# A change to a kernel

A Trainium2 kernel in Tile for eight cores. Each change is traced through the code before it is run; then its result is given, and at the end why.

## The inputs

From the reference program:

~~~python
kernel_name = 'mk_adaln_d1_jaxref_r8_64adff'
~~~

The reference program's inputs, by name, type and shape, before any split over the cores:

~~~text
L0_attn_x: bfloat16 [4, 512, 256]
L0_attn_B: bfloat16 [128, 256]
L0_attn_C: bfloat16 [256, 128]
L0_attn_D: bfloat16 [256]
L0_ffn_gate_w: bfloat16 [8, 256]
L0_ffn_w1: bfloat16 [8, 512, 256]
L0_ffn_w2: bfloat16 [8, 256, 512]
L0_ffn_w3: bfloat16 [8, 512, 256]
L0_c: bfloat16 [4, 256]
L0_wmod: bfloat16 [256, 1536]
~~~

## The kernel

This version passes the check below.

~~~python
from contextlib import ExitStack
from concourse import mybir
import concourse.bass as bass
from concourse.libnrt import PhysicalAddress, get_dma_mask_from_physical, logical_to_physical_core_id
ACT = mybir.ActivationFunctionType
ALU = mybir.AluOpType
AX = mybir.AxisListType
ENG = mybir.EngineType
BF = mybir.dt.bfloat16
F32 = mybir.dt.float32
U32 = mybir.dt.uint32
I32 = mybir.dt.int32
CAP = 96
ORDER = """
gE P0_0 P0_1 G0a P1_0 gA P1_1 P3_0 xe0aA G0b P3_1 xe0bA den xe0bD kp1 P2_1 P2_0 kp2 U1_1 G1 si_1 xe0aD most U1_0
rden U3_0 kp3 xe1D gS kp4 xe1A G2 sm si_0 U1_2 xe2D U1_3 xe2A gt ac_0 si_3 cw gM si_2 id0 G3 id1 U3_2 U3_1 xe3D ac_1
ac_2 PT_6 xe3A pt_6 U1_4 PT_1 PT_2 PT_0 U3_3 load ac_3 pt_1 pt_2 DN_1 si_4 cs_1 DN_2 cs_2 yb_1 U3_4 pt_0 C_1 PT_4
yb_2 C_2 ac_4 PT_3 pt_3 DN_3 pt_4 U1_6 cs_0 si_6 DN_0 cs_6 cs_3 yb_3 C_3 cs_4 DN_4 U1_5 yb_0 U3_5 yb_4 C_4 si_5 ac_5
PT_7 U1_7 PT_5 U3_6 pt_7 U3_7 si_7 pt_5 ac_6 cs_7 cs_5 DN_5 ac_7 DN_6 yb_5 DN_7 yb_6 C_5 C_0 yb_7 C_6 C_7
"""
GROUPS = [list(range(8))]
def input_shard_spec():
    return {
        "L0_attn_x": (("core_a", "core_b"), "hbm", None),
        "L0_c": (("core_a", "core_b"), None),
    }
def route(arm):
    rank = arm.logical % 8
    base = arm.logical - rank
    phys = [logical_to_physical_core_id(base + r, arm.node_id_4, trn_type="TRN2") for r in range(8)]
    assert phys[rank] == arm.pa.phys, (arm, phys)
    masks = [get_dma_mask_from_physical(p, phys[0]) for p in phys]
    total = sum(bin(m).count("1") for m in masks)
    to0 = PhysicalAddress.from_phys(phys[0], node_id=arm.node_id_4)
    return rank, to0, masks[rank], total
def kernel(tc, ins, outs):
    nc = tc.nc
    x, c = ins["L0_attn_x"], ins["L0_c"]
    Bw, Cw, Dw = ins["L0_attn_B"], ins["L0_attn_C"], ins["L0_attn_D"]
    gw, wmod = ins["L0_ffn_gate_w"], ins["L0_wmod"]
    w1, w2, w3 = ins["L0_ffn_w1"], ins["L0_ffn_w2"], ins["L0_ffn_w3"]
    out = outs[0]
    PE, DVE, SC, POOL, SP = nc.tensor, nc.vector, nc.scalar, nc.gpsimd, nc.sync
    with ExitStack() as es:
        sb = es.enter_context(tc.sbuf_pool(name="sb", bufs=1))
        wk = es.enter_context(tc.sbuf_pool(name="wk", bufs=8))
        ov = es.enter_context(tc.sbuf_pool(name="ov", bufs=2))
        pg = es.enter_context(tc.psum_pool(name="pg", bufs=3))
        pb = es.enter_context(tc.psum_pool(name="pb", bufs=4))
        po = es.enter_context(tc.psum_pool(name="po", bufs=1))
        es.enter_context(tc.manual_schedule())
        def tile(shape, dt, name):
            return sb.tile(shape, dt, name=name)
        def gbank(shape, dt, name):
            return pg.tile(shape, dt, name=name, tag="g")
        def bbank(shape, dt, name):
            return pb.tile(shape, dt, name=name, tag="b")
        def obank(shape, dt, name):
            return po.tile(shape, dt, name=name, tag="o")
        xs = tile([128, 2, 256], BF, "xs")
        cr = tile([2, 128], BF, "cr")
        wa = tile([128, 2, 768], BF, "wa")
        wb = tile([128, 2, 512], BF, "wb")
        gbw = tile([128, 2, 256], BF, "gbw")
        Bn = tile([128, 256], BF, "Bn")
        Cn = tile([128, 2, 128], BF, "Cn")
        gn = tile([9, 256], BF, "gn")
        W1 = [tile([128, 2, 2560], BF, "W1_0"), tile([128, 2, 1536], BF, "W1_1")]
        W3 = [tile([128, 2, 2560], BF, "W3_0"), tile([128, 2, 1536], BF, "W3_1")]
        W2 = [tile([128, 4, 1280], BF, "W2_0"), tile([128, 4, 512], BF, "W2_1"), tile([128, 4, 256], BF, "W2_2")]
        def place(W, firsts, e):
            n = max(m for m, f in enumerate(firsts) if f <= e)
            return W[n], e - firsts[n]
        def up_w(W, e, hb, j):
            w, k = place(W, (0, 5), e)
            return w[:, hb, k * 512 + j * 128:k * 512 + (j + 1) * 128]
        def down_w(e, j):
            w, k = place(W2, (0, 5, 7), e)
            return w[:, j, k * 256:(k + 1) * 256]
        wmv = wmod[:, :].rearrange("(k p) n -> p k n", p=128)
        w1f = w1[:, :, :].rearrange("e i h -> (e i) h")
        w3f = w3[:, :, :].rearrange("e i h -> (e i) h")
        w2f = w2[:, :, :].rearrange("e h i -> (e h) i")
        warm = tile([128, 512], BF, "warm")
        dummy = tile([128, 1], BF, "dummy")
        DVE.memset(warm[:], 0.0)
        SC.activation(dummy[:], warm[:, 0:1], ACT.Silu)
        SP.dma_start(out=xs[:], in_=x[0].rearrange("(t p) d -> p t d", p=128))
        SP.dma_start(out=wa[:, 0], in_=wmv[:, 0, 0:768])
        SP.dma_start(out=cr[:], in_=c[0].rearrange("(k p) -> k p", p=128))
        SP.dma_start(out=wa[:, 1], in_=wmv[:, 1, 0:768])
        SP.dma_start(out=Bn[:], in_=Bw[:, :])
        SP.dma_start(out=wb[:], in_=wmv[:, :, 768:1280])
        SP.dma_start(out=Cn[:], in_=Cw[:, :].rearrange("(p k) n -> p k n", k=2))
        SP.dma_start_transpose(out=W1[0][:], in_=w1f[0:2560, :])
        SP.dma_start_transpose(out=W3[0][:], in_=w3f[0:2560, :])
        SP.dma_start_transpose(out=W2[0][:], in_=w2f[0:1280, :])
        SP.dma_start_transpose(out=W1[1][:], in_=w1f[2560:4096, :])
        SP.dma_start_transpose(out=W3[1][:], in_=w3f[2560:4096, :])
        SP.dma_start_transpose(out=W2[1][:], in_=w2f[1280:1792, :])
        SP.dma_start_transpose(out=W2[2][:], in_=w2f[1792:2048, :])
        wps = gbank([128, 512], F32, "wps")
        def fill(n, w=512):
            for _ in range(n):
                PE.matmul(wps[:, 0:w], warm[:, 0:128], warm[:, 0:w], start=True, stop=True)
        mhalf = tile([128, 2], F32, "mhalf")
        idf = tile([128, 128], F32, "idf")
        idb = tile([128, 128], BF, "idb")
        ones = tile([128, 128], BF, "ones")
        tri = tile([128, 128], BF, "tri")
        iot = tile([128, 8], F32, "iot")
        kx = tile([128, 2, 2, 8], F32, "kx")
        iob = tile([128, CAP], F32, "iob")
        POOL.memset(mhalf[:], -0.5)
        POOL.memset(idf[:], 0.0)
        POOL.affine_select(out=idf[:], in_=idf[:], compare_op=ALU.not_equal, fill=1.0,
                           base=0, pattern=[[-1, 128]], channel_multiplier=1)
        POOL.tensor_copy(idb[:], idf[:])
        POOL.dma_start(out=gn[0:8, :], in_=gw[:, :])
        POOL.dma_start(out=gn[8:9, :], in_=Dw[:].unsqueeze(0))
        POOL.memset(ones[:], 1.0)
        sc = tile([128, 2], BF, "sc")
        cps = bbank([128, 2], BF, "cps")
        fill(6)
        PE.transpose(cps[:], cr[:], idb[0:2, 0:2])
        SC.activation(sc[:], cps[:], ACT.Silu)
        fill(1)
        st1 = tile([128, 2, 6], F32, "st1")
        mv1 = tile([128, 2, 2], F32, "mv1")
        ve1 = tile([128, 2], F32, "ve1")
        rs1 = tile([128, 2], F32, "rs1")
        xn = tile([128, 2, 256], F32, "xn")
        mod = tile([128, 4, 2], F32, "mod")
        mod2 = tile([128, 2, 2], F32, "mod2")
        scb = tile([128, 2, 128], BF, "scb")
        gab = tile([128, 2, 2], F32, "gab")
        ca1 = tile([128, 2], F32, "ca1")
        gas = tile([128, 2, 2], F32, "gas")
        ga = tile([128, 2, 2], F32, "ga")
        gad = tile([128, 2], F32, "gad")
        for t in range(2):
            DVE.bn_stats(st1[:, t], xs[:, t])
        for t in range(2):
            DVE.bn_aggr(mv1[:, t], st1[:, t])
        DVE.tensor_scalar(ve1[:], mv1[:, :, 1], 1e-5, None, op0=ALU.add)
        POOL.tensor_tensor(rs1[:], ve1[:], mhalf[:], ALU.pow)
        POOL.affine_select(out=tri[:], in_=ones[:], compare_op=ALU.is_gt, fill=0.0,
                           base=0, pattern=[[1, 128]], channel_multiplier=-1)
        POOL.affine_select(out=tri[:], in_=tri[:], compare_op=ALU.not_equal, fill=-256.0,
                           base=0, pattern=[[-1, 128]], channel_multiplier=1)
        def modcols(w, cols):
            mps = bbank([128, len(cols)], F32, "mps")
            for n, col in enumerate(cols):
                for kb in range(2):
                    PE.matmul(mps[:, n:n + 1], w[:, kb, col], sc[:, kb:kb + 1], start=(kb == 0), stop=(kb == 1))
            return mps
        def block(j):
            return slice(j * 128, (j + 1) * 128)
        def xnorm(t):
            DVE.tensor_scalar(xn[:, t], xs[:, t], mv1[:, t, 0:1], rs1[:, t:t + 1],
                              op0=ALU.subtract, op1=ALU.mult)
        mpsA = modcols(wa, [block(n) for n in range(6)] + [slice(512 + k, 767 + k, 2) for k in range(2)])
        SC.activation(mod[:].rearrange("p a b -> p (a b)"), mpsA[:], ACT.Copy)
        SC.activation(gab[:].rearrange("p a b -> p (a b)"), mpsA[:, 4:8], ACT.Abs, scale=2.0)
        bt_ps = bbank([128, 256], BF, "bt_ps")
        for hb in range(2):
            PE.transpose(bt_ps[:, hb * 128:(hb + 1) * 128], Bn[:, hb * 128:(hb + 1) * 128], idb[:])
        BT = tile([128, 2, 128], F32, "BT")
        SC.activation(BT[:].rearrange("p a b -> p (a b)"), bt_ps[:], ACT.Copy)
        fill(1)
        xnorm(0)
        xnorm(1)
        DVE.tensor_scalar(ca1[:], mod[:, 1], 1.0, None, op0=ALU.add)
        DVE.tensor_scalar(gas[:], mod[:, 2:4], 0.0, 0.5, op0=ALU.is_ge, op1=ALU.subtract)
        DVE.scalar_tensor_tensor(ga[:], gab[:], 0.5, gas[:], op0=ALU.max, op1=ALU.mult)
        g_ps = bbank([128, 2, 10], BF, "g_ps")
        for hb in range(2):
            PE.transpose(g_ps[:, hb, 0:9], gn[:, hb * 128:(hb + 1) * 128], idb[0:9, 0:9])
        xT_ps = [gbank([128, 2, 128], F32, "xT_ps") for _ in range(2)]
        for t in range(2):
            for hb in range(2):
                PE.transpose(xT_ps[t][:, hb], xn[:, t, hb * 128:(hb + 1) * 128], idf[:])
        Cg = tile([128, 2, 128], BF, "Cg")
        dg = tile([128, 2, 128], F32, "dg")
        DVE.tensor_scalar(Cg[:, 0], Cn[:, 0], ga[:, 1, 0:1], None, op0=ALU.mult)
        POOL.tensor_scalar(Cg[:, 1], Cn[:, 1], ga[:, 1, 1:2], None, op0=ALU.mult)
        with nc.allow_non_contiguous_dma(reason="a block of columns"):
            POOL.dma_start(out=gbw[:], in_=wmv[:, :, 1280:1536])
        POOL.tensor_copy(scb[:], sc[:].unsqueeze(2).to_broadcast([128, 2, 128]))
        idg = [tile([128, 136], BF, f"idg{t}") for t in range(2)]
        for t in range(2):
            POOL.tensor_copy(idg[t][:, 0:128], idb[:])
        POOL.memset(kx[:], 1.0)
        POOL.iota(iot[:], pattern=[[1, 8]], base=0, channel_multiplier=0,
                  allow_small_or_imprecise_dtypes=True)
        POOL.iota(iob[:], pattern=[[1, CAP]], base=-256, channel_multiplier=0,
                  allow_small_or_imprecise_dtypes=True)
        gT = tile([128, 2, 9], F32, "gT")
        DVE.tensor_copy(gT[:], g_ps[:, :, 0:9])
        DVE.tensor_tensor(gad[:], ga[:, 0], gT[:, :, 8], ALU.mult)
        hT = tile([128, 2, 256], F32, "hT")
        for t in range(2):
            tok = slice(t * 128, (t + 1) * 128)
            if t == 1:
                for hb in range(2):
                    DVE.tensor_scalar(hT[:, hb, tok], xT_ps[t][:, hb], ca1[:, hb:hb + 1], mod[:, 0, hb:hb + 1],
                                      op0=ALU.mult, op1=ALU.add)
            else:
                for hb in range(2):
                    SC.activation(hT[:, hb, tok], xT_ps[t][:, hb], ACT.Identity, bias=mod[:, 0, hb:hb + 1],
                                  scale=ca1[:, hb:hb + 1])
        for hb in range(2):
            DVE.tensor_scalar(dg[:, hb], idb[:], gad[:, hb:hb + 1], None, op0=ALU.mult)
        mpsB = modcols(wb, [block(n) for n in range(4)])
        SC.activation(mod2[:].rearrange("p a b -> p (a b)"), mpsB[:], ACT.Copy)
        ct_ps = bbank([128, 256], F32, "ct_ps")
        for k in range(2):
            PE.matmul(ct_ps[:, k::2], Cg[:, k], idb[:], start=True, stop=True)
        CT = tile([128, 256], F32, "CT")
        DVE.tensor_copy(CT[:], ct_ps[:])
        stT = tile([128, 256], F32, "stT")
        for t in range(2):
            tok = slice(t * 128, (t + 1) * 128)
            st_ps = gbank([128, 128], F32, "st_ps")
            for hb in range(2):
                PE.matmul(st_ps[:], BT[:, hb], hT[:, hb, tok], start=(hb == 0), stop=(hb == 1))
            SC.activation(stT[:, tok], st_ps[:], ACT.Tanh)
        x1 = tile([128, 2, 256], F32, "x1")
        x1T = tile([128, 2, 256], F32, "x1T")
        st2 = tile([128, 2, 6], F32, "st2")
        mv2 = tile([128, 2, 2], F32, "mv2")
        ve2 = tile([128, 2], F32, "ve2")
        rs2 = tile([128, 2], F32, "rs2")
        at = [[bbank([128, 128], F32, "at") for _ in range(2)] for _ in range(2)]
        def atD(t):
            for hb in range(2):
                PE.matmul(at[t][hb][:], hT[:, hb, t * 128:(t + 1) * 128], dg[:, hb], start=True, stop=False)
        def atS(t, hb):
            PE.matmul(at[t][hb][:], stT[:, t * 128:(t + 1) * 128], CT[:, hb * 128:(hb + 1) * 128],
                      start=False, stop=True)
            DVE.tensor_tensor(x1[:, t, hb * 128:(hb + 1) * 128], at[t][hb][:],
                              xs[:, t, hb * 128:(hb + 1) * 128], ALU.add)
        def x1trans(t):
            x2 = gbank([128, 2, 128], F32, "x2")
            for hb in range(2):
                PE.transpose(x2[:, hb], x1[:, t, hb * 128:(hb + 1) * 128], idf[:])
            SC.activation(x1T[:, :, t * 128:(t + 1) * 128], x2[:], ACT.Copy)
        cb1 = tile([128, 2], F32, "cb1")
        gcs = tile([128, 2, 2, 8], F32, "gcs")
        gch = tile([128, 2, 2, 8], BF, "gch")
        gcl = tile([128, 2, 2, 8], BF, "gcl")
        gf = tile([128, 2, 8], F32, "gf")
        lb0 = tile([128, 8], F32, "lb0")
        DVE.tensor_scalar(cb1[:], mod2[:, 1], 1.0, None, op0=ALU.add)
        DVE.tensor_tensor(gcs[:, 1], gT[:, :, 0:8], mod2[:, 0].unsqueeze(2).to_broadcast([128, 2, 8]), ALU.mult)
        DVE.tensor_tensor(gcs[:, 0], gT[:, :, 0:8], cb1[:].unsqueeze(2).to_broadcast([128, 2, 8]), ALU.mult)
        DVE.tensor_copy(gch[:], gcs[:])
        DVE.tensor_tensor(gcl[:], gcs[:], gch[:], ALU.subtract)
        atD(0)
        mg_ps = obank([128, 2, 8], F32, "mg_ps")
        for hb in range(2):
            PE.matmul(mg_ps[:], ones[:], gch[:, :, hb], start=(hb == 0), stop=False)
        for hb in range(2):
            PE.matmul(mg_ps[:], ones[:], gcl[:, :, hb], start=False, stop=(hb == 1))
        DVE.scalar_tensor_tensor(gf[:], mg_ps[:, 0:1].to_broadcast([128, 2, 8]), -1.0 / 256, gcs[:, 0],
                                 op0=ALU.mult, op1=ALU.add)
        atS(0, 0)
        atS(0, 1)
        DVE.bn_stats(st2[:, 0], x1[:, 0])
        atD(1)
        atS(1, 0)
        atS(1, 1)
        DVE.bn_stats(st2[:, 1], x1[:, 1])
        x1trans(0)
        x1trans(1)
        DVE.bn_aggr(mv2[:, 0], st2[:, 0])
        DVE.tensor_copy(lb0[:], mg_ps[:, 1])
        DVE.bn_aggr(mv2[:, 1], st2[:, 1])
        DVE.tensor_scalar(ve2[:], mv2[:, :, 1], 1e-5, None, op0=ALU.add)
        POOL.tensor_tensor(rs2[:], ve2[:], mhalf[:], ALU.pow)
        lr = bbank([128, 2, 8], F32, "lr")
        for t in range(2):
            for hb in range(2):
                PE.matmul(lr[:, t], x1T[:, hb, t * 128:(t + 1) * 128], gf[:, hb],
                          start=(hb == 0), stop=(hb == 1))
        oacc = obank([128, 512], F32, "oacc")
        PE.matmul(oacc[:], idf[:], x1[:].rearrange("p t d -> p (t d)"), start=True, stop=False)
        sh = [128, 2, 2, 8]
        lg = tile([128, 2, 8], F32, "lg")
        m8 = tile([128, 2, 8], F32, "m8")
        i8 = tile([128, 2, 8], U32, "i8")
        nmr = tile([128, 2], F32, "nmr")
        xn2b = tile([128, 2, 256], BF, "xn2b")
        oh = tile(sh, BF, "oh")
        la = tile([128, 2, 8], F32, "la")
        dd = tile(sh, F32, "dd")
        ff = tile(sh, F32, "ff")
        kp = tile(sh, F32, "kp")
        dm = tile(sh, F32, "dm")
        th = tile(sh, F32, "th")
        den = tile(sh, F32, "den")
        sm = tile([128, 2, 2], F32, "sm")
        gt = tile([128, 2, 2], F32, "gt")
        cw = tile(sh, F32, "cw")
        f2 = lambda a: a[:].rearrange("p a b e -> p (a b e)")
        mb = m8[:, :, 0:2].unsqueeze(3).to_broadcast(sh)
        lb = lg[:].unsqueeze(2).to_broadcast(sh)
        for t in range(2):
            DVE.scalar_tensor_tensor(lg[:, t], lr[:, t], rs2[:, t:t + 1], lb0[:], op0=ALU.mult, op1=ALU.add)
        SC.activation(la[:], lg[:], ACT.Abs)
        for t in range(2):
            DVE.max(m8[:, t], lg[:, t])
        DVE.scalar_tensor_tensor(nmr[:], mv2[:, :, 0], -1.0, rs2[:], op0=ALU.mult, op1=ALU.mult)
        for t in range(2):
            SC.activation(xn2b[:, t], x1[:, t], ACT.Identity, bias=nmr[:, t:t + 1], scale=rs2[:, t:t + 1])
        for t in range(2):
            DVE.max_index(i8[:, t], m8[:, t], lg[:, t])
        DVE.tensor_tensor(dd[:], lb, mb, ALU.subtract)
        DVE.tensor_tensor(oh[:], iot[:].unsqueeze(1).unsqueeze(1).to_broadcast(sh),
                          i8[:, :, 0:2].unsqueeze(3).to_broadcast(sh), ALU.is_equal)
        pos = bbank([128, 2, 8], F32, "pos")
        for k in range(2):
            PE.matmul(pos[:, 0], tri[:], oh[:, 0, k], start=(k == 0), stop=(k == 1))
        for k in range(2):
            PE.matmul(pos[:, 1], ones[:], oh[:, 0, k], start=(k == 0), stop=False)
        for k in range(2):
            PE.matmul(pos[:, 1], tri[:], oh[:, 1, k], start=False, stop=(k == 1))
        DVE.tensor_scalar(f2(dm), f2(dd), 0.0, None, op0=ALU.min)
        SC.activation(f2(th), f2(dm), ACT.Tanh, scale=0.5)
        DVE.tensor_tensor(ff[:], la[:].unsqueeze(2).to_broadcast(sh), mb, ALU.max)
        DVE.tensor_scalar(kx[:, :, 1], oh[:, :, 0], -1.0, 1.0, op0=ALU.mult, op1=ALU.add)
        cnt_ps = bbank([128, 8], F32, "cnt_ps")
        for n in range(4):
            PE.matmul(cnt_ps[:], ones[:], oh[:, n // 2, n % 2], start=(n == 0), stop=(n == 3))
        P = [tile([128, 2, 2, CAP], BF, f"P{q}") for q in range(4)]
        posf = tile([128, 2, 8], F32, "posf")
        DVE.tensor_copy(posf[:], pos[:])
        def onehot(eng, e, t):
            eng.tensor_scalar(P[e // 2][:, t, e % 2], iob[:], posf[:, t, e:e + 1], None, op0=ALU.is_equal)
        for e in range(4, 8):
            for t in range(2):
                onehot(POOL, e, t)
        xe = [tile([128, 2, 2 * CAP], BF, f"xe{q}") for q in range(4)]
        most = tile([128, 1], I32, "most")
        gba = tile([128, 256], F32, "gba")
        gbs = tile([128, 256], F32, "gbs")
        gb = tile([128, 256], F32, "gb")
        xg, pt, cs, sg, hg, yg, pe1, pe3, pTp, yps, misc = ({} for _ in range(11))
        def gather(q, e0=0, e1=2):
            c0, c1 = e0 * CAP, e1 * CAP
            if e0 == 0:
                xg[q] = [gbank([128, 2 * CAP], F32, "xg") for _ in range(2)]
            for hb in range(2):
                for t in range(2):
                    PE.matmul(xg[q][hb][:, c0:c1], xn2b[:, t, hb * 128:(hb + 1) * 128],
                              P[q][:, t, e0:e1].rearrange("p e c -> p (e c)"), start=(t == 0), stop=(t == 1))
        def xe_act(q, e0=0, e1=2):
            c = slice(e0 * CAP, e1 * CAP)
            SC.activation(xe[q][:, 1, c], xg[q][1][:, c], ACT.Identity, bias=mod2[:, 0, 1:2], scale=cb1[:, 1:2])
        def xe_dve(q, e0=0, e1=2):
            c = slice(e0 * CAP, e1 * CAP)
            DVE.tensor_scalar(xe[q][:, 0, c], xg[q][0][:, c], cb1[:, 0:1], mod2[:, 0, 0:1],
                              op0=ALU.mult, op1=ALU.add)
        def half(e, W):
            p = bbank([128, 4 * CAP], F32, "p")
            for j in range(4):
                for hb in range(2):
                    PE.matmul(p[:, j * CAP:(j + 1) * CAP], up_w(W, e, hb, j),
                              xe[e // 2][:, hb, (e % 2) * CAP:(e % 2 + 1) * CAP],
                              start=(hb == 0), stop=(hb == 1))
            return p
        def up1(e):
            pe1[e] = half(e, W1)
        def silu(e):
            sg[e] = wk.tile([128, 4 * CAP], BF, name="s", tag="s")
            SC.activation(sg[e][:], pe1[e][:], ACT.Silu)
        def up3(e):
            pe3[e] = half(e, W3)
        def act(e):
            hg[e] = wk.tile([128, 4 * CAP], BF, name="h", tag="h")
            DVE.tensor_tensor(hg[e][:], sg[e][:], pe3[e][:], ALU.mult)
        def ptrans(e):
            pTp[e] = gbank([CAP, 2, 136], F32, "pT")
            for t in range(2):
                PE.matmul(pTp[e][:, t], P[e // 2][:, t, e % 2], idg[t][:], start=True, stop=True)
        def ptcopy(e):
            pt[e] = wk.tile([CAP, 2, 136], BF, name="pt", tag="pt")
            SC.activation(pt[e][:], pTp[e][:], ACT.Copy)
        def slotgate(e):
            cs[e] = wk.tile([CAP, 1], F32, name="cs", tag="cs")
            DVE.tensor_tensor(cs[e][:], pt[e][:, 0, 128 + e:129 + e], pt[e][:, 1, 128 + e:129 + e], ALU.add)
        def down(e):
            yps[e] = gbank([CAP, 256], F32, "ye")
            for j in range(4):
                PE.matmul(yps[e][:], hg[e][:, j * CAP:(j + 1) * CAP], down_w(e, j), start=(j == 0), stop=(j == 3))
        def yscale(e):
            yg[e] = wk.tile([CAP, 256], BF, name="yb", tag="yb")
            DVE.scalar_tensor_tensor(yg[e][:], yps[e][:], cs[e][:], gb[0:CAP], op0=ALU.mult, op1=ALU.mult)
        last = [w for w in ORDER.split() if w[:2] == "C_"][-1]
        def combine(e):
            for t in range(2):
                PE.matmul(oacc[:, t * 256:(t + 1) * 256], pt[e][:, t, 0:128], yg[e][:],
                          start=False, stop=(last == f"C_{e}" and t == 1))
        def gate_rows():
            misc["gb"] = bbank([128, 256], F32, "gbps")
            for kb in range(2):
                PE.matmul(misc["gb"][:], scb[:, kb], gbw[:, kb], start=(kb == 0), stop=(kb == 1))
        def load_most():
            misc["full"] = nc.values_load(
                most[0:1, 0:1], engines=[ENG.PE, ENG.DVE, ENG.Activation], min_val=0, max_val=256,
                skip_runtime_bounds_check_because="it counts some of 256 tokens")
        steps = {
            "most": lambda: DVE.tensor_reduce(most[:], cnt_ps[:], axis=AX.X, op=ALU.max),
            "load": load_most,
            "G0a": lambda: gather(0, 0, 1), "G0b": lambda: gather(0, 1, 2),
            "xe0aA": lambda: xe_act(0, 0, 1), "xe0bA": lambda: xe_act(0, 1, 2),
            "xe0aD": lambda: xe_dve(0, 0, 1), "xe0bD": lambda: xe_dve(0, 1, 2),
            "gE": gate_rows,
            "gA": lambda: SC.activation(gba[:], misc["gb"][:], ACT.Abs, scale=2.0),
            "gS": lambda: DVE.tensor_scalar(gbs[:], misc["gb"][:], 0.0, 0.5, op0=ALU.is_ge, op1=ALU.subtract),
            "gM": lambda: DVE.scalar_tensor_tensor(gb[:], gba[:], 0.5, gbs[:], op0=ALU.max, op1=ALU.mult),
            "kp1": lambda: DVE.scalar_tensor_tensor(f2(kp), f2(ff), -0.02, f2(dd), op0=ALU.mult, op1=ALU.is_le),
            "den": lambda: DVE.tensor_scalar(f2(den), f2(th), -1.0, 1.0, op0=ALU.mult, op1=ALU.add),
            "kp2": lambda: DVE.tensor_tensor(f2(kp), f2(kp), f2(kx), ALU.mult),
            "rden": lambda: DVE.reciprocal(f2(den), f2(den)),
            "kp3": lambda: DVE.scalar_tensor_tensor(f2(kp), f2(th), 1.0, f2(kp), op0=ALU.add, op1=ALU.mult),
            "kp4": lambda: DVE.tensor_tensor(f2(kp), f2(kp), f2(den), ALU.mult),
            "sm": lambda: DVE.tensor_reduce(sm[:], kp[:], axis=AX.X, op=ALU.add),
            "gt": lambda: DVE.reciprocal(gt[:], sm[:]),
            "cw": lambda: DVE.tensor_tensor(cw[:], oh[:], gt[:].unsqueeze(3).to_broadcast(sh), ALU.mult),
            "id0": lambda: DVE.tensor_tensor(idg[0][:, 128:136], cw[:, 0, 0], cw[:, 0, 1], ALU.add),
            "id1": lambda: DVE.tensor_tensor(idg[1][:, 128:136], cw[:, 1, 0], cw[:, 1, 1], ALU.add),
        }
        for q in range(1, 4):
            steps[f"G{q}"] = lambda q=q: gather(q)
            steps[f"xe{q}A"] = lambda q=q: xe_act(q)
            steps[f"xe{q}D"] = lambda q=q: xe_dve(q)
        for e in range(8):
            for key, step in (("U1", up1), ("si", silu), ("U3", up3), ("ac", act), ("PT", ptrans), ("pt", ptcopy),
                              ("cs", slotgate), ("DN", down), ("yb", yscale), ("C", combine)):
                steps[f"{key}_{e}"] = lambda step=step, e=e: step(e)
            for t in range(2):
                steps[f"P{e}_{t}"] = lambda e=e, t=t: onehot(DVE, e, t)
        for w in ORDER.split():
            steps[w]()
        full = misc["full"]
        fin = [tile([128, 256], BF, f"fin{t}") for t in range(2)]
        for t in range(2):
            SC.activation(fin[t][:], oacc[:, t * 256:(t + 1) * 256], ACT.Copy)
        with tc.If(full > CAP):
            xo = tile([128, 2, 256], BF, "xo")
            for hb in range(2):
                xp = gbank([128, 256], BF, "xp")
                for t in range(2):
                    PE.transpose(xp[:, t * 128:(t + 1) * 128], xn2b[:, t, hb * 128:(hb + 1) * 128], idb[:])
                DVE.tensor_scalar(xo[:, hb], xp[:], cb1[:, hb:hb + 1], mod2[:, 0, hb:hb + 1],
                                  op0=ALU.mult, op1=ALU.add)
            zd = tile([128, 2, 256], F32, "zd")
            combf = tile([128, 2, 8], F32, "combf")
            DVE.memset(zd[:], 0.0)
            for t in range(2):
                DVE.tensor_copy(combf[:, t], idg[t][:, 128:136])
            for e in range(8):
                ha = []
                for j0 in (0, 2):
                    pd = []
                    for W in (W1, W3):
                        p = bbank([128, 2, 256], F32, "pd")
                        for j in range(2):
                            for hb in range(2):
                                PE.matmul(p[:, j], up_w(W, e, hb, j0 + j), xo[:, hb],
                                          start=(hb == 0), stop=(hb == 1))
                        pd.append(p)
                    sd = ov.tile([128, 2, 256], BF, name="sd", tag="sd")
                    SC.activation(sd[:], pd[0][:], ACT.Silu)
                    hd = ov.tile([128, 2, 256], BF, name="hd", tag="hd")
                    DVE.tensor_tensor(hd[:], sd[:], pd[1][:], ALU.mult)
                    ha.append(hd)
                for t in range(2):
                    yd = gbank([128, 256], F32, "yd")
                    for j in range(4):
                        PE.matmul(yd[:], ha[j // 2][:, j % 2, t * 128:(t + 1) * 128],
                                  down_w(e, j), start=(j == 0), stop=(j == 3))
                    DVE.scalar_tensor_tensor(zd[:, t], yd[:], combf[:, t, e:e + 1], zd[:, t],
                                             op0=ALU.mult, op1=ALU.add)
            for t in range(2):
                DVE.tensor_tensor(zd[:, t], zd[:, t], gb[:], ALU.mult)
                DVE.tensor_tensor(fin[t][:], zd[:, t], x1[:, t], ALU.add)
        every = [tile([128, 8, 256], BF, f"every{t}") for t in range(2)]
        ov = out[:, :, :].rearrange("b s d -> (b s) d").rearrange("(r t p) d -> t p r d", r=8, t=2)
        with tc.collective(replica_groups=GROUPS, shared_outs=[ev[:] for ev in every], sems=2) as cc:
            for arm in tc.SwitchCoreId([ENG.Pool, ENG.SP]):
                rank, to0, mask, total = route(arm)
                for t in range(2):
                    cc.remote_dma(every[t][:, rank], fin[t][:], remote_sem=cc.sems[t],
                                  pid=to0.pnc, routing_id=to0.rid, dma_engine_mask=mask)
                if rank == 0:
                    for t in range(2):
                        cc.wait_inc(cc.sems[t], total, acquire=[every[t][:]])
                        SP.dma_start(out=ov[t], in_=every[t][:])
~~~

## The check

Each version is built for the chip and then run in the instruction-level simulator with its race detector on. The run must end, and the outputs must be finite and agree with the reference within bounds. A version can fail by a data race, a semaphore race, a deadlock, NaN or inf, wrong values, a read of memory that it has not written, or a refusal by the build. The simulator fills memory that was never written with NaN and refuses most reads of bytes that still belong to an earlier tile. Tile gives a tile its slot at its first write; tiles of one tag take their slots in the order in which the code first writes them, while other ready work may be reordered; a deadlock over slots is found when the kernel is built. The race detector takes semaphore waits and drains, with what follows from them, as order. Queue order serves between TensorE's matmuls and transposes, except in the row-tile case below; on another engine it does not order a compute instruction's write after an earlier compute instruction's read, whatever the distance. It also counts as data races, when nothing orders them, two engines on one PSUM bank and 32-partition quadrant, reads included; two matmuls from different row tiles of one tiling mode into one bank and quadrant; and two Pool instructions in which different Q7 cores both read or both write the same 16 partitions, the cores being counted from each operand's start partition. A wait on an engine's compute instruction covers its earlier compute instructions. Most reads of SBUF or PSUM bytes last written under another tensor's name are refused, padding included.

## Change 1, to the kernel above

~~~diff
--- before.py
+++ after.py
@@ -12,11 +12,12 @@
 I32 = mybir.dt.int32
 CAP = 96
 ORDER = """
-gE P0_0 P0_1 G0a P1_0 gA P1_1 P3_0 xe0aA G0b P3_1 xe0bA den xe0bD kp1 P2_1 P2_0 kp2 U1_1 G1 si_1 xe0aD most U1_0
-rden U3_0 kp3 xe1D gS kp4 xe1A G2 sm si_0 U1_2 xe2D U1_3 xe2A gt ac_0 si_3 cw gM si_2 id0 G3 id1 U3_2 U3_1 xe3D ac_1
-ac_2 PT_6 xe3A pt_6 U1_4 PT_1 PT_2 PT_0 U3_3 load ac_3 pt_1 pt_2 DN_1 si_4 cs_1 DN_2 cs_2 yb_1 U3_4 pt_0 C_1 PT_4
-yb_2 C_2 ac_4 PT_3 pt_3 DN_3 pt_4 U1_6 cs_0 si_6 DN_0 cs_6 cs_3 yb_3 C_3 cs_4 DN_4 U1_5 yb_0 U3_5 yb_4 C_4 si_5 ac_5
-PT_7 U1_7 PT_5 U3_6 pt_7 U3_7 si_7 pt_5 ac_6 cs_7 cs_5 DN_5 ac_7 DN_6 yb_5 DN_7 yb_6 C_5 C_0 yb_7 C_6 C_7
+posf P5_0 P0_0 P0_1 P1_0 P4_1 G0a P1_1 P2_1 xe0aD P2_0 G0b xe0aA P3_1 gE P6_1 P3_0 U1_0 G1 xe0bA ff xe0bD most kp1
+den xe1D U1_1 kp2 gA xe1A P5_1 U3_1 gS P6_0 si_0 si_1 P4_0 U1_3 kp3 G2 rden xe2A kp4 xe2D P7_0 sm U1_2 ac_1 si_3
+si_2 gt P7_1 U3_3 load cw id0 id1 G3 U1_4 xe3D U3_2 gM xe3A ac_3 PT_2 pt_2 PT_0 PT_5 pt_5 cs_2 U3_0 PT_3 pt_0 U3_4
+pt_3 ac_0 cs_5 cs_0 PT_1 pt_1 PT_6 cs_3 pt_6 DN_1 DN_0 ac_2 cs_1 yb_1 si_4 DN_3 yb_0 C_1 C_0 cs_6 PT_4 yb_3 U1_5 C_3
+ac_4 pt_4 si_5 DN_4 U1_6 cs_4 U1_7 yb_4 C_4 U3_6 PT_7 U3_5 DN_2 si_6 U3_7 ac_6 si_7 ac_5 DN_5 pt_7 cs_7 yb_2 ac_7
+yb_5 DN_6 yb_6 DN_7 C_2 yb_7 C_6 C_5 C_7
 """
 GROUPS = [list(range(8))]
 def input_shard_spec():
@@ -230,6 +231,8 @@
         st2 = tile([128, 2, 6], F32, "st2")
         mv2 = tile([128, 2, 2], F32, "mv2")
         ve2 = tile([128, 2], F32, "ve2")
+        nm2 = tile([128, 2], F32, "nm2")
+        nmr = tile([128, 2], F32, "nmr")
         rs2 = tile([128, 2], F32, "rs2")
         at = [[bbank([128, 128], F32, "at") for _ in range(2)] for _ in range(2)]
         def atD(t):
@@ -277,7 +280,9 @@
         DVE.tensor_copy(lb0[:], mg_ps[:, 1])
         DVE.bn_aggr(mv2[:, 1], st2[:, 1])
         DVE.tensor_scalar(ve2[:], mv2[:, :, 1], 1e-5, None, op0=ALU.add)
+        DVE.tensor_scalar(nm2[:], mv2[:, :, 0], -1.0, None, op0=ALU.mult)
         POOL.tensor_tensor(rs2[:], ve2[:], mhalf[:], ALU.pow)
+        POOL.tensor_tensor(nmr[:], nm2[:], rs2[:], ALU.mult)
         lr = bbank([128, 2, 8], F32, "lr")
         for t in range(2):
             for hb in range(2):
@@ -289,7 +294,6 @@
         lg = tile([128, 2, 8], F32, "lg")
         m8 = tile([128, 2, 8], F32, "m8")
         i8 = tile([128, 2, 8], U32, "i8")
-        nmr = tile([128, 2], F32, "nmr")
         xn2b = tile([128, 2, 256], BF, "xn2b")
         oh = tile(sh, BF, "oh")
         la = tile([128, 2, 8], F32, "la")
@@ -307,17 +311,16 @@
         lb = lg[:].unsqueeze(2).to_broadcast(sh)
         for t in range(2):
             DVE.scalar_tensor_tensor(lg[:, t], lr[:, t], rs2[:, t:t + 1], lb0[:], op0=ALU.mult, op1=ALU.add)
+        for t in range(2):
+            SC.activation(xn2b[:, t], x1[:, t], ACT.Identity, bias=nmr[:, t:t + 1], scale=rs2[:, t:t + 1])
         SC.activation(la[:], lg[:], ACT.Abs)
         for t in range(2):
             DVE.max(m8[:, t], lg[:, t])
-        DVE.scalar_tensor_tensor(nmr[:], mv2[:, :, 0], -1.0, rs2[:], op0=ALU.mult, op1=ALU.mult)
-        for t in range(2):
-            SC.activation(xn2b[:, t], x1[:, t], ACT.Identity, bias=nmr[:, t:t + 1], scale=rs2[:, t:t + 1])
         for t in range(2):
             DVE.max_index(i8[:, t], m8[:, t], lg[:, t])
-        DVE.tensor_tensor(dd[:], lb, mb, ALU.subtract)
         DVE.tensor_tensor(oh[:], iot[:].unsqueeze(1).unsqueeze(1).to_broadcast(sh),
                           i8[:, :, 0:2].unsqueeze(3).to_broadcast(sh), ALU.is_equal)
+        DVE.tensor_tensor(dd[:], lb, mb, ALU.subtract)
         pos = bbank([128, 2, 8], F32, "pos")
         for k in range(2):
             PE.matmul(pos[:, 0], tri[:], oh[:, 0, k], start=(k == 0), stop=(k == 1))
@@ -327,19 +330,15 @@
             PE.matmul(pos[:, 1], tri[:], oh[:, 1, k], start=False, stop=(k == 1))
         DVE.tensor_scalar(f2(dm), f2(dd), 0.0, None, op0=ALU.min)
         SC.activation(f2(th), f2(dm), ACT.Tanh, scale=0.5)
-        DVE.tensor_tensor(ff[:], la[:].unsqueeze(2).to_broadcast(sh), mb, ALU.max)
         DVE.tensor_scalar(kx[:, :, 1], oh[:, :, 0], -1.0, 1.0, op0=ALU.mult, op1=ALU.add)
         cnt_ps = bbank([128, 8], F32, "cnt_ps")
         for n in range(4):
             PE.matmul(cnt_ps[:], ones[:], oh[:, n // 2, n % 2], start=(n == 0), stop=(n == 3))
         P = [tile([128, 2, 2, CAP], BF, f"P{q}") for q in range(4)]
         posf = tile([128, 2, 8], F32, "posf")
-        DVE.tensor_copy(posf[:], pos[:])
         def onehot(eng, e, t):
-            eng.tensor_scalar(P[e // 2][:, t, e % 2], iob[:], posf[:, t, e:e + 1], None, op0=ALU.is_equal)
-        for e in range(4, 8):
-            for t in range(2):
-                onehot(POOL, e, t)
+            at = pos if e == 0 else posf
+            eng.tensor_scalar(P[e // 2][:, t, e % 2], iob[:], at[:, t, e:e + 1], None, op0=ALU.is_equal)
         xe = [tile([128, 2, 2 * CAP], BF, f"xe{q}") for q in range(4)]
         most = tile([128, 1], I32, "most")
         gba = tile([128, 256], F32, "gba")
@@ -350,6 +349,8 @@
             c0, c1 = e0 * CAP, e1 * CAP
             if e0 == 0:
                 xg[q] = [gbank([128, 2 * CAP], F32, "xg") for _ in range(2)]
+            else:
+                xg[q] = [bbank([128, 2 * CAP], F32, "xg") for _ in range(2)]
             for hb in range(2):
                 for t in range(2):
                     PE.matmul(xg[q][hb][:, c0:c1], xn2b[:, t, hb * 128:(hb + 1) * 128],
@@ -402,7 +403,7 @@
                 PE.matmul(oacc[:, t * 256:(t + 1) * 256], pt[e][:, t, 0:128], yg[e][:],
                           start=False, stop=(last == f"C_{e}" and t == 1))
         def gate_rows():
-            misc["gb"] = bbank([128, 256], F32, "gbps")
+            misc["gb"] = gbank([128, 256], F32, "gbps")
             for kb in range(2):
                 PE.matmul(misc["gb"][:], scb[:, kb], gbw[:, kb], start=(kb == 0), stop=(kb == 1))
         def load_most():
@@ -410,6 +411,8 @@
                 most[0:1, 0:1], engines=[ENG.PE, ENG.DVE, ENG.Activation], min_val=0, max_val=256,
                 skip_runtime_bounds_check_because="it counts some of 256 tokens")
         steps = {
+            "posf": lambda: DVE.tensor_copy(posf[:], pos[:]),
+            "ff": lambda: DVE.tensor_tensor(ff[:], la[:].unsqueeze(2).to_broadcast(sh), mb, ALU.max),
             "most": lambda: DVE.tensor_reduce(most[:], cnt_ps[:], axis=AX.X, op=ALU.max),
             "load": load_most,
             "G0a": lambda: gather(0, 0, 1), "G0b": lambda: gather(0, 1, 2),
@@ -440,7 +443,7 @@
                               ("cs", slotgate), ("DN", down), ("yb", yscale), ("C", combine)):
                 steps[f"{key}_{e}"] = lambda step=step, e=e: step(e)
             for t in range(2):
-                steps[f"P{e}_{t}"] = lambda e=e, t=t: onehot(DVE, e, t)
+                steps[f"P{e}_{t}"] = lambda e=e, t=t: onehot(DVE if e < 4 else POOL, e, t)
         for w in ORDER.split():
             steps[w]()
         full = misc["full"]
~~~

### Trace

1. Hunks in order.
 - `ORDER`: a new interleaving. `posf`, `ff` and `P4_*` to `P7_*` become steps, and `G0b` now comes between `xe0aD` and `xe0aA`.
 - `nm2` is added and `nmr` is declared earlier, both [128, 2] F32 in SBUF.
 - A DVE `nm2` write and a POOL `nmr` multiply replace the DVE `scalar_tensor_tensor`.
 - The `xn2b` activations move ahead of `la`, and `oh` moves ahead of `dd`.
 - `ff` and `posf` leave the straight code. `onehot` reads `pos` (PSUM, tag "b") when `e == 0`, otherwise `posf`. The POOL loop for experts 4 to 7 goes.
 - `gather` gets an `else` that makes two new `bbank` tiles of [128, 192] F32 when `e0 != 0`.
 - `gate_rows` moves from tag "b" (4 slots) to tag "g" (3 slots).
 - The step table gains `posf` and `ff`, and `P{e}` picks DVE for `e < 4`, else POOL.

2. `nmr`: `DVE.tensor_scalar(nm2[:], mv2[:, :, 0], -1.0, ...)` follows both `bn_aggr` lines, so `mv2` is full. `POOL.tensor_tensor(nmr[:], nm2[:], rs2[:], ALU.mult)` has only SBUF operands, which GpSimd may use. Could the POOL read of `rs2` meet a different core's write? Both instructions start at partition 0 and cover 128 partitions, so each core reads what it wrote itself; Tile also orders the tracked read after write. The value is -mean * rs, as before. `xn2b` reads `nmr` and `rs2` after both are written.

3. `onehot` for expert 0 is a DVE `tensor_scalar` with `iob` from SBUF and a [128, 1] F32 pointer scalar from PSUM. The Trainium skill's PSUM page limits a VectorE instruction to one PSUM tensor input and does not count pointer scalars, so this operand is legal. For `e >= 4` POOL reads `posf`, which is SBUF. `posf` is the first word of `ORDER`, so every reader follows its write. The local name `at` in `onehot` hides the outer list only inside that function.

4. Producers before consumers in `ORDER`:
 - `P0_0 P0_1` precede `G0a`, and `P1_0 P1_1` precede `G0b`.
 - `P2_*` and `P3_*` precede `G1`.
 - `P5_0 P4_1 P5_1 P4_0` precede `G2`.
 - `P6_1 P6_0 P7_0 P7_1` precede `G3`.
 - `ff` precedes `kp1`; `den` precedes `rden`; `kp3`, `rden`, `kp4`, `sm`, `gt`, `cw` and `id0 id1` stand in that order.
 - The first `PT` comes after `id1`, and `C_7` is last in the list, matching `last`.

5. Tag "g", 3 slots, in code order. `G0a` takes two and `gE` takes the third. `G1` needs two: the first `G0a` tile is read by `xe0aD`, which precedes. The second `G0a` tile has whatever readers the later steps bind to it (step 7), all before `G1` in any case. `G2` follows `xe1D xe1A`, and `gA gS` free the gate bank. `G3` follows `xe2A xe2D`. In the middle, `PT_0` and `PT_3` are open together. Near the end `DN_4` is freed by `yb_4`, then `PT_7`, `DN_2`, `DN_5` fill three; `pt_7` and `yb_2` precede `DN_6`. No allocation precedes the release that it needs.

6. Tag "b", 4 slots. After `lr` come `pos`, `cnt_ps` and the two `G0b` tiles.
 - `U1_0` is fifth and takes `pos`, whose readers `posf P0_0 P0_1` are earlier.
 - `U1_1` follows `most`, which frees `cnt_ps`. `U3_1` and `U1_3` come after `xe0bA xe0bD`, which free the gather banks.
 - `U1_2` follows `si_0 si_1`.
 - Middle: `U1_4`, `U3_2`, `U3_0`, `U3_4` are open at once, exactly four (`ac_3` has freed `U3_3`). `ac_0`, `ac_2`, `si_4` precede `U1_5`.
 - End: `U1_6`, `U1_7`, `U3_6`, `U3_5` fill four, and `si_6` precedes `U3_7`.
 So the build meets no slot cycle here.

7. What does `xe0aA` read now? By hand:
 - `G0a` is `gather(0, 0, 1)`: `e0 == 0`, so `xg[0]` becomes two "g" tiles, call them A0 and A1. Columns 0:96 of each are written.
 - `xe0aD` reads `xg[q][0][:, c]` with c = 0:96, which is A0. Written.
 - `G0b` is `gather(0, 1, 2)`: `e0 == 1`, so the new `else` runs `xg[q] = [bbank(...) for _ in range(2)]`. The binding becomes B0 and B1. The matmuls write `xg[q][hb][:, c0:c1]` with c0, c1 = 96, 192, so only columns 96:192 of B0 and B1.
 - `xe0aA` is `xe_act(0, 0, 1)`: c = 0:96, and it reads `xg[q][1][:, c]`. At this call `xg[0]` is already [B0, B1], so the read is B1 columns 0:96.

8. Does anything write B1 columns 0:96? The only writers of `xg[0]` are the two gathers, and the closure looks up `xg[q]` when the step is called, not when it is defined. A1 columns 0:96 hold the wanted gather and lose every reader. `G1` makes its own entry under key 1. So no line writes B1 columns 0:96 before the read.

9. What lies there? The eight tag-"b" tiles before this, in the order of writing, include four `at` tiles of [128, 128] F32, then `lr`, `pos`, `cnt_ps`. Whichever slot B1 receives, an earlier tile covered at least part of those bytes: `at` covers columns 0:128 of its bank. A matmul with `start=True` clears written-bits over the bank but puts data only in its own columns, as the Trainium skill's PSUM page says for `first_mm`; bytes outside the output keep their old data. So columns 0:96 of B1 still belong to an earlier tensor, and the simulator refuses such a read.

10. Could this show first as something else? Tile orders `xe0aA` after the writes of B1 and reuses the slot after its earlier readers, so the stale bytes are not a race. The read has a legal shape, [128, 96] F32 on ScalarE from PSUM, so no operand rule is broken. Were the read allowed, expert 0 would get wrong rows in `xe[0][:, 1, 0:96]`, but that comes later. The other uses close: `xe0bA` and `xe0bD` read columns 96:192 of B1 and B0, both written.

11. Remaining: the gate bank in tag "g" is read by `gA` and `gS`, both after `gE`; `gM` follows both. The overflow branch and the collective are unchanged.

12. Weighing: slots, producers and operands close, so the build should end. The one fault does not depend on the schedule: `G0b` rebinds `xg[0]` before `xe0aA`, which then reads PSUM columns that its tile never wrote. The forecast is a refused read of another tile's bytes.

Verdict before the run: it reads memory that it has not written, or goes out of bounds (chance of passing: 3 in 100).

### Result

The version read memory that it had not written, or went out of bounds.

~~~text
concourse.bass_interp.WorkerFailure: Worker process crashed during simulation: 1 (exit code 1), 2 (exit code 1), 3 (exit code 1), 4 (exit code 1), 5 (exit code 1), 6 (exit code 1), 7 (exit code 1), 8 (exit code 1)
Worker 1 raised RuntimeError: Attempt to read data for psum tensor xg_421 (id: 26) accessed memory that's potentially conflicting with
- at_293 (line 58, id: 12)
- lr_343 (line 58, id: 19)
~~~

## Trying a fix

Steps 7 to 9 found this: `xg_421` (id 26) is the second tag-"b" gather tile, B1, which `xe0aA` reads at unwritten columns 0:96. `at_293` (id 12) and `lr_343` (id 19) earlier held its slot. Each gather must keep its own entry, keyed by `e0`.

~~~diff
--- before.py
+++ after.py
@@ -349,17 +349,17 @@
             c0, c1 = e0 * CAP, e1 * CAP
             if e0 == 0:
-                xg[q] = [gbank([128, 2 * CAP], F32, "xg") for _ in range(2)]
+                xg[q, e0] = [gbank([128, 2 * CAP], F32, "xg") for _ in range(2)]
             else:
-                xg[q] = [bbank([128, 2 * CAP], F32, "xg") for _ in range(2)]
+                xg[q, e0] = [bbank([128, 2 * CAP], F32, "xg") for _ in range(2)]
             for hb in range(2):
                 for t in range(2):
-                    PE.matmul(xg[q][hb][:, c0:c1], xn2b[:, t, hb * 128:(hb + 1) * 128],
+                    PE.matmul(xg[q, e0][hb][:, c0:c1], xn2b[:, t, hb * 128:(hb + 1) * 128],
                               P[q][:, t, e0:e1].rearrange("p e c -> p (e c)"), start=(t == 0), stop=(t == 1))
         def xe_act(q, e0=0, e1=2):
             c = slice(e0 * CAP, e1 * CAP)
-            SC.activation(xe[q][:, 1, c], xg[q][1][:, c], ACT.Identity, bias=mod2[:, 0, 1:2], scale=cb1[:, 1:2])
+            SC.activation(xe[q][:, 1, c], xg[q, e0][1][:, c], ACT.Identity, bias=mod2[:, 0, 1:2], scale=cb1[:, 1:2])
         def xe_dve(q, e0=0, e1=2):
             c = slice(e0 * CAP, e1 * CAP)
-            DVE.tensor_scalar(xe[q][:, 0, c], xg[q][0][:, c], cb1[:, 0:1], mod2[:, 0, 0:1],
+            DVE.tensor_scalar(xe[q][:, 0, c], xg[q, e0][0][:, c], cb1[:, 0:1], mod2[:, 0, 0:1],
                               op0=ALU.mult, op1=ALU.add)
         def half(e, W):
~~~

`xe0aA` now reads A1 columns 0:96, which `G0a` wrote, while `xe0bA` and `xe0bD` keep B1 and B0. The whole gathers of `G1` to `G3` use `e0` 0 on both sides. A1 gains a reader, but `xe0aA` precedes `G1`, so the three "g" slots suffice, and no tile is added. A second fault hidden behind the first is the remaining risk, and it looks small. Chance of passing: 90 in 100.

The patched version passed the check.

The pass confirms the lookup fault and bears out the slot counts of the new `ORDER`; the patched version was not run on a chip. The patch cures the fault: it adds no wait by hand and gives up no part of the change, since `G0b` keeps its own banks and its place before `xe0aA`. Moving `xe0aA` ahead of `G0b` would also give it the right tile, but would give up that place.

## Why change 1 failed

The deciding rule, that most reads of bytes last written under another tensor's name are refused, is the check's. In the passing kernel `G0b` also preceded one reader, `xe0aD`, but only `e0 == 0` bound `xg[q]`, so both gathers filled the same tiles. A chip would be harmed too (not run): the Trainium skill's PSUM page says that bytes a matmul does not write keep their old data, so expert 0 would be fed leftover values.

The trace in hindsight. The forecast was right, and for the real cause. Step 7 decided it by running `G0a`, `xe0aD`, `G0b`, `xe0aA` in order with the binding of `xg[0]` at each call; step 8 found no writer of columns 0:96.

Step 9 is false in "The eight tag-"b" tiles before this": there are 13, namely `cps`, `mpsA`, `bt_ps`, `g_ps`, `mpsB`, `ct_ps`, four `at`, `lr`, `pos` and `cnt_ps`. The conclusion does not depend on that count. Step 9 left the slot open; the message settles it as one held by `lr` and by an `at`. Reaching the simulator confirmed that the build of the failing version meets no slot cycle, as steps 5 and 6 found. The pass of the patched version shows the same for that version, where `xe0aA` reads the tile of `G0a`.

To carry over. When a change makes a helper rebind a shared dictionary entry to new tiles on a second, partial call, run the step order by hand and check which tile each later reader looks up, and whether that tile's columns were written.
